# A change to a kernel

A Trainium2 kernel in Tile for eight cores. Each change is traced through the code before it is run; then its result is given, and at the end why.

## The inputs

From the reference program:

~~~python
kernel_name = 'mk_macaron_d1_jaxref_r4_38c966'
~~~

The reference program's inputs, by name, type and shape, before any split over the cores:

~~~text
L0_attn_x: bfloat16 [4, 512, 512]
L0_attn_w_in: bfloat16 [2560, 512]
L0_attn_w_out: bfloat16 [512, 512]
L0_ffn_switch_w: bfloat16 [8, 262144]
L0_ffn_switch_b: bfloat16 [8]
L0_ffn_w1: bfloat16 [8, 32, 32]
L0_ffn_b1: bfloat16 [8, 32]
L0_ffn_w2: bfloat16 [8, 32, 32]
L0_ffn_b2: bfloat16 [8, 32]
L0_ffn_w3: bfloat16 [512, 512]
L0_ffn_b3: bfloat16 [512]
~~~

## The kernel

This version passes the check below.

~~~python
import ml_dtypes
import numpy as np
import concourse.bass as bass
from concourse import mybir
from concourse.libnrt import (
    TRN2_NUM_CORES_PER_NODE as NODE,
    PhysicalAddress,
    get_dma_mask_from_physical,
    logical_to_physical_core_id,
)
BF = mybir.dt.bfloat16
F32 = mybir.dt.float32
U32 = mybir.dt.uint32
I32 = mybir.dt.int32
OP = mybir.AluOpType
AF = mybir.ActivationFunctionType
AX = mybir.AxisListType
GROUPS = [list(range(8))]
LN_EPS = 1e-5
RMS_EPS = 1.1920928955078125e-07
def input_shard_spec():
    return {}
def _constants():
    p = np.arange(128)
    ident = np.eye(128)
    same = (p[:, None] % 32 == p[None, :] % 32)
    spread = np.stack([same & (p[:, None] // 32 == c) for c in range(4)], 1).astype(np.float32)
    diag = (p[:, None] % 32 == np.arange(32)[None, :]).astype(np.float32)
    heads = np.zeros((128, 4, 32))
    for j in range(4):
        heads[p, j, 4 * j + p // 32] = 1.0
    cb = np.concatenate(
        [ident, 2 * ident, diag, heads.reshape(128, 128), spread.reshape(128, 512)], 1
    ).astype(ml_dtypes.bfloat16)
    headsT = np.tile(heads.transpose(2, 1, 0).reshape(32, 512), (4, 1)).astype(ml_dtypes.bfloat16)
    batch = (p[:, None] // 32 == np.arange(4)[None, :]).astype(np.float32)
    odd = np.broadcast_to(np.array([[0.0, 1.0]]), (128, 2))
    cf = np.concatenate([ident, batch, odd], 1).astype(np.float32)
    return cb, headsT, cf
def kernel(tc, ins, outs):
    ET = mybir.EngineType
    with tc.manual_schedule(engines={ET.PE, ET.DVE, ET.Activation, ET.SP, ET.Pool}):
        _body(tc, ins, outs)
def _body(tc, ins, outs):
    ET = mybir.EngineType
    nc = tc.nc
    x = ins["L0_attn_x"]
    w_in, w_out = ins["L0_attn_w_in"], ins["L0_attn_w_out"]
    sw, sb = ins["L0_ffn_switch_w"], ins["L0_ffn_switch_b"]
    w1, b1 = ins["L0_ffn_w1"], ins["L0_ffn_b1"]
    w2, b2 = ins["L0_ffn_w2"], ins["L0_ffn_b2"]
    w3, b3 = ins["L0_ffn_w3"], ins["L0_ffn_b3"]
    out = outs[0]
    cb_np, headsT_np, cf_np = _constants()
    cb_d = nc.inline_tensor(cb_np, name="c_bf")
    headsT_d = nc.inline_tensor(headsT_np, name="c_headsT")
    cf_d = nc.inline_tensor(cf_np, name="c_f32")
    with tc.sbuf_pool(name="c", bufs=1) as cp, tc.sbuf_pool(name="w", bufs=2) as wp, tc.psum_pool(
        name="ps", bufs=4
    ) as pp, tc.psum_pool(name="acc", bufs=3) as ap_, tc.psum_pool(name="dm", bufs=1) as dp:
        def ps(dt=F32, shape=(128, 512)):
            return pp.tile(list(shape), dt, name="ps", tag="ps")
        def acc():
            return ap_.tile([128, 512], F32, name="acc", tag="acc")
        zb = cp.tile([128, 512], BF, name="zb")
        nc.vector.memset(zb[:], 0.0)
        dum = dp.tile([128, 512], F32, name="dum")
        def keep_warm(n):
            for _ in range(n):
                nc.tensor.matmul(dum[:], zb[:, 0:128], zb[:], start=True, stop=True)
        mhalf = cp.tile([128, 8], F32, name="mhalf")
        nc.gpsimd.memset(mhalf[:], -0.5)
        econst = cp.tile([128, 8], F32, name="econst")
        nc.gpsimd.memset(econst[:], float(np.e))
        warm = cp.tile([128, 1], F32, name="warm")
        nc.gpsimd.tensor_tensor(warm[:], econst[:, 0:1], mhalf[:, 0:1], OP.pow)
        sw3 = sw[:, :].rearrange("e (s d) -> s e d", d=512)
        xs = [cp.tile([128, 2, 256], BF, name="xs%d" % g) for g in range(2)]
        ws = cp.tile([128, 8, 256], BF, name="ws")
        cf = cp.tile([128, 134], F32, name="cf")
        xr = cp.tile([128, 2, 512], BF, name="xr")
        W = cp.tile([128, 2, 8, 512], BF, name="W")
        def after(i, what):
            tc.add_manual_dep(
                i.ins, what.ins.name, mybir.DependencyInfo(mybir.DependencyClass.Sync, mybir.DependencyReason.DATA),
                reason="loads start behind an exchange")
        x_rows = x[:, :, :].rearrange("b s d -> (b s) d")
        for arm in tc.SwitchCoreId([ET.SP, ET.Activation], n=NODE):
            r = arm.logical % 8
            for g, eng in enumerate((nc.sync, nc.scalar)):
                eng.dma_start(
                    out=xs[g][:],
                    in_=x[2 * g : 2 * g + 2, r * 64 : r * 64 + 64, :].rearrange("b s (h d) -> (s h) b d", h=2))
            nc.sync.dma_start(out=cf[:], in_=cf_d[:, :])
            for h, eng in enumerate((nc.sync, nc.scalar)):
                eng.dma_start(
                    out=ws[:, 4 * h : 4 * h + 4],
                    in_=sw3[r * 64 : r * 64 + 64, 4 * h : 4 * h + 4, :].rearrange("s e (h d) -> (s h) e d", h=2))
            nc.sync.dma_start(out=xr[:], in_=x_rows[r * 256 : r * 256 + 256, :].rearrange("(t p) d -> p t d", p=128))
        nc.scalar.preload_act_table(AF.Sqrt)
        half_sp = nc.sync.partition_id() % 2
        pid = nc.vector.partition_id()
        slot = (pid // 2) * 2
        half = pid % 2
        wn = cp.tile([128, 2, 2, 32], BF, name="wn")
        nc.gpsimd.dma_start(out=wn[:, 0], in_=w1[:, :, :].rearrange("(c e) f d -> (e f) c d", c=2))
        nc.gpsimd.dma_start(out=wn[:, 1], in_=w2[:, :, :].rearrange("(c e) f d -> (e f) c d", c=2))
        rows = cp.tile([1, 2568], BF, name="rows")
        for w, b in enumerate((b1, b2)):
            nc.gpsimd.dma_start(
                out=rows[:, w * 1024 : w * 1024 + 1024].rearrange("o (e h f) -> o e h f", e=8, h=4),
                in_=b[None, :, None, :].broadcast_to([1, 8, 4, 32]))
        C = cp.tile([128, 928], BF, name="C")
        nc.gpsimd.dma_start(out=C[:], in_=cb_d[:, :])
        nc.gpsimd.dma_start(out=rows[:, 2048:2560], in_=b3[None, :])
        nc.gpsimd.dma_start(out=rows[:, 2560:2568], in_=sb[None, :])
        headsT = cp.tile([128, 4, 128], BF, name="headsT")
        nc.gpsimd.dma_start(out=headsT[:].rearrange("p a b -> p (a b)"), in_=headsT_d[:, :])
        b3row, sbrow = rows[:, 2048:2560], rows[:, 2560:2568]
        idents = cp.tile([128, 2, 128], F32, name="idents")
        for i, f in enumerate((0.5, 2.0)):
            nc.gpsimd.tensor_scalar(idents[:, i], cf[:, 0:128], f, None, OP.mult)
        identh, identd = idents[:, 0], idents[:, 1]
        identb = cp.tile([128, 128], BF, name="identb")
        nc.gpsimd.tensor_scalar(identb[:], cf[:, 0:128], 0.5, None, OP.mult)
        headsQ = cp.tile([128, 4, 4, 128], BF, name="headsQ")
        ident, ident2, DG = C[:, 0:128], C[:, 128:256], C[:, 256:288]
        HEADS = C[:, 288:416].rearrange("p (j h) -> p j h", j=4)
        SPREAD = C[:, 416:928].rearrange("p (e m) -> p e m", e=4)
        W1all = cp.tile([128, 8, 4, 32], BF, name="W1all")
        nc.vector.memset(W1all[:], 0.0)
        W2all = cp.tile([128, 8, 32], BF, name="W2all")
        ball = cp.tile([128, 2, 8], F32, name="ball")
        epst = cp.tile([128, 1], F32, name="epst")
        nc.vector.memset(epst[:], LN_EPS)
        ones1 = cp.tile([1, 128], BF, name="ones1")
        nc.vector.memset(ones1[:], 1.0)
        ones2 = cp.tile([128, 128], BF, name="ones2")
        nc.gpsimd.memset(ones2[:], 1.0)
        onesf = cp.tile([128, 128], F32, name="onesf")
        nc.vector.memset(onesf[:], 1.0)
        every = [cp.tile([128, 8, 512], BF, name="every%d" % t) for t in range(2)]
        def diag_logits(pst, nm):
            msk = wp.tile([128, 8, 32], F32, name="msk" + nm)
            nc.vector.tensor_tensor(
                msk[:], pst.rearrange("p (e m) -> p e m", e=8), DG[:, None, :].broadcast_to([128, 8, 32]), OP.mult)
            part = wp.tile([128, 8], F32, name="part" + nm)
            nc.vector.reduce_sum(part[:], msk[:], AX.X)
            return part
        class Exchange:
            def __init__(self, dst):
                self.dst = dst
                self.cm = tc.collective(replica_groups=GROUPS, shared_outs=[dst], sems=1)
                self.cc = self.cm.__enter__()
            def send(self, src):
                (recv,) = self.cc.sems
                inc = self.cc.remote_dma_broadcast_einops(self.dst, src, remote_sem=recv, repeat="R p f -> S p R f")
                self.cc.wait_inc(recv, inc, acquire=[self.dst])
                self.cm.__exit__(None, None, None)
        def transpose_token_tile(src, dst, t, ev):
            pt = ps(BF, (128, 4, 128))
            for j in range(4):
                nc.tensor.transpose(pt[:, j, :], src[:, j * 128 : (j + 1) * 128], ident)
            ev(dst[:, t], pt[:])
        def layernorms(srcs, dst, keep, st, nm, fill, then):
            mv = wp.tile([128, 2, 2], F32, name="mv" + nm)
            rs = wp.tile([128, 2], F32, name="rs" + nm)
            for t in range(2):
                w = 512 // len(srcs[t])
                for i, src in enumerate(srcs[t]):
                    nc.vector.bn_stats(st[:, t, 6 * i : 6 * i + 6], src[:, 0:w])
                    nc.scalar.copy(keep[:, t, w * i : w * i + w], src[:, 0:w])
                nc.vector.bn_aggr(mv[:, t, :], st[:, t, :])
                nc.gpsimd.tensor_tensor(rs[:, t : t + 1], mv[:, t, 1:2], mhalf[:, 0:1], OP.pow)
            fill()
            for t in range(2):
                nc.vector.tensor_scalar(dst[:, t], keep[:, t], mv[:, t, 0:1], rs[:, t : t + 1], OP.subtract, OP.mult)
                then(t)
        RW = cp.tile([128, 2, 64], BF, name="RW")
        exs = [cp.tile([128, 8], F32, name="ex%d" % i) for i in range(2)]
        never = "max_index over 8 values"
        def ffn(L, xT, fin_acc, nm, ex, early, cut, w3s=None):
            top = wp.tile([128, 8], F32, name="top" + nm)
            idx = wp.tile([128, 8], U32, name="idx" + nm)
            nc.vector.max(top[:], L[:])
            nc.vector.max_index(idx[:], top[:], L[:])
            dl = wp.tile([128, 7], F32, name="dl" + nm)
            nc.vector.tensor_scalar(dl[:], top[:, 1:8], top[:, 0:1], None, OP.subtract)
            nc.gpsimd.tensor_tensor(ex[:, 1:8], econst[:, 1:8], dl[:], OP.pow)
            early()
            def expert(k, engines):
                return nc.values_load(
                    idx[0:1, k : k + 1], engines=engines, min_val=0, max_val=7, skip_runtime_bounds_check_because=never)
            H = wp.tile([128, 2, 2, 512], BF, name="H" + nm)
            z = wp.tile([128, 2, 512], BF, name="z" + nm)
            W2 = wp.tile([128, 2, 32], BF, name="W2" + nm)
            ei, ev = [], [expert(k, [ET.DVE]) for k in range(2)]
            for t in range(2):
                for k in range(2):
                    hp = ps()
                    if t == 0:
                        ei.append(expert(k, [ET.PE, ET.Activation]))
                    nc.tensor.matmul(
                        hp[:], W1all[:, bass.ds(ei[k], 1)].rearrange("p o h f -> p (o h f)"),
                        xT[:, t].rearrange("p j m -> p (j m)"), start=True, stop=True)
                    nc.scalar.activation(H[:, t, k], hp[:], AF.Gelu, bias=ball[:, 0, bass.ds(ei[k], 1)])
            w2 = [W2all[:, bass.ds(e, 1), :].rearrange("p o d -> p (o d)") for e in ev]
            nc.vector.tensor_copy(W2[:, 0], w2[0])
            nc.vector.tensor_scalar(W2[:, 1], w2[1], ex[:, 1:2], None, OP.mult)
            sm = wp.tile([128, 1], F32, name="sm" + nm)
            nc.vector.reduce_sum(sm[:], ex[:], AX.X)
            b2s = wp.tile([128, 1], F32, name="b2s" + nm)
            nc.vector.scalar_tensor_tensor(
                b2s[:], ball[:, 1, bass.ds(ev[1], 1)], ex[:, 1:2], ball[:, 1, bass.ds(ev[0], 1)], OP.mult, OP.add)
            rsm = wp.tile([128, 1], F32, name="rsm" + nm)
            nc.vector.reciprocal(rsm[:], sm[:])
            b2g = wp.tile([128, 1], F32, name="b2g" + nm)
            nc.vector.tensor_tensor(b2g[:], b2s[:], rsm[:], OP.mult)
            xb = wp.tile([128, 2, 512], BF, name="xb" + nm)
            b2b = wp.tile([128, 128], BF, name="b2b" + nm)
            if w3s is not None:
                nc.vector.tensor_scalar(b2b[:], ones2[:], b2g[:], None, OP.mult)
            o = [None, None]
            def experts_out(t, k):
                if k == 0:
                    o[t] = ps()
                for h in range(4):
                    g = slice(32 * h, 32 * h + 32)
                    nc.tensor.matmul(
                        o[t][g, :], W2[g, k], H[g, t, k], start=(k == 0), stop=(k == 1), tile_position=(32 * h, 32 * h))
            def residual(t):
                add = xT[:, t].rearrange("p j m -> p (j m)")
                if w3s is None:
                    nc.vector.tensor_scalar(xb[:, t], add, b2g[:], None, OP.add)
                    add = xb[:, t]
                for q in range(2):
                    m = slice(256 * q, 256 * q + 256)
                    nc.vector.scalar_tensor_tensor(z[:, t, m], o[t][:, m], rsm[:], add[:, m], OP.mult, OP.add)
            def bias2(t, lo, hi):
                nc.tensor.matmul(fin_acc[t, lo][:, 0 : hi - lo], b2b[:], w3s[:, lo:hi], start=False, stop=False)
            def project(t, lo, hi):
                for j in range(4):
                    nc.tensor.matmul(
                        fin_acc[t, lo][:, 0 : hi - lo], z[:, t, j * 128 : (j + 1) * 128], w3T[:, j, lo:hi],
                        start=False, stop=(j == 3))
            if w3s is None:
                for t in range(2):
                    for k in range(2):
                        experts_out(t, k)
                    residual(t)
                for c in cut:
                    project(*c)
            else:
                for k in range(2):
                    experts_out(0, k)
                residual(0)
                experts_out(1, 0)
                for c in cut[:2]:
                    bias2(*c)
                for c in cut[:2]:
                    project(*c)
                experts_out(1, 1)
                residual(1)
                for c in cut[2:]:
                    bias2(*c)
                for c in cut[2:]:
                    project(*c)
        ev1 = cp.tile([128, 8, 8], F32, name="ev1")
        ex1 = Exchange(ev1[:])
        keep_warm(14)
        st2 = cp.tile([128, 4, 2, 6], F32, name="st2")
        mvs = cp.tile([128, 4, 2], F32, name="mvs")
        sds = cp.tile([128, 4], F32, name="sds")
        rss = cp.tile([128, 4], F32, name="rss")
        nbs = cp.tile([128, 1], F32, name="nbs")
        xsn = cp.tile([128, 4, 256], BF, name="xsn")
        P = [slice(0, 2), slice(2, 4)]
        def half_stats(b):
            nc.vector.bn_stats(st2[:, b, 0, :], xs[b // 2][:, b % 2, :])
        def other_half(g):
            nc.vector.stream_shuffle(st2[:, P[g], 1, :], st2[:, P[g], 0, :], [p ^ 1 for p in range(32)])
        def deviations(g):
            for b in range(4)[P[g]]:
                nc.vector.bn_aggr(mvs[:, b, :], st2[:, b].rearrange("p h s -> p (h s)"))
            nc.scalar.activation(sds[:, P[g]], mvs[:, P[g], 1], AF.Sqrt, bias=epst[:])
        def inverse(g):
            nc.vector.reciprocal(rss[:, P[g]], sds[:, P[g]])
        def normalise_batch(b):
            nc.vector.tensor_scalar(xsn[:, b, :], xs[b // 2][:, b % 2, :], mvs[:, b, 0:1], rss[:, b : b + 1], OP.subtract, OP.mult)
        for b in range(3):
            half_stats(b)
        other_half(0)
        half_stats(3)
        deviations(0)
        other_half(1)
        deviations(1)
        inverse(0)
        BSEL = cp.tile([128, 128], F32, name="BSEL")
        nc.vector.tensor_scalar(BSEL[:], onesf[:], cf[:, bass.ds(128 + pid // 2, 1)], None, OP.mult)
        nbs_i = nc.vector.scalar_tensor_tensor(nbs[:], mvs[:, 1, 0:1], -1.0, rss[:, 1:2], OP.mult, OP.mult)
        after(nc.sync.dma_start(out=W[:, 0, 0:4], in_=sw3[bass.ds(half_sp * 256, 128), 0:4, :]), nbs_i)
        nc.scalar.activation(xsn[:, 1, :], xs[0][:, 1, :], AF.Identity, bias=nbs[:], scale=rss[:, 1:2])
        normalise_batch(0)
        inverse(1)
        nc.vector.transpose(out=RW[:, 0, 0:32], in_=wn[:, 0, 0, :])
        for b in (2, 3):
            normalise_batch(b)
        nc.vector.transpose(out=RW[:, 0, 32:64], in_=wn[:, 1, 0, :])
        nc.vector.transpose(out=RW[:, 1, 0:32], in_=wn[:, 0, 1, :])
        nc.vector.transpose(out=RW[:, 1, 32:64], in_=wn[:, 1, 1, :])
        lps = ps()
        for dc in range(8):
            for b in range(4):
                nc.tensor.matmul(
                    lps[32 * b : 32 * b + 32, 0:256], xsn[:, b, dc * 32 : dc * 32 + 32], ws[:, :, dc * 32 : dc * 32 + 32],
                    start=(dc == 0), stop=(dc == 7), tile_position=(0, 32 * b))
        wps = ps(F32, (128, 8, 64))
        for e in range(8):
            nc.tensor.matmul(wps[:, e], SPREAD[:, e % 4], RW[:, e // 4, :], start=True, stop=True)
        for h in range(4):
            nc.scalar.copy(W1all[32 * h : 32 * h + 32, :, h, :], wps[32 * h : 32 * h + 32, :, 0:32])
        nc.scalar.copy(W2all[:], wps[:, :, 32:64])
        bps = ps()
        for e in range(16):
            nc.tensor.matmul(bps[:, e : e + 1], rows[:, e * 128 : e * 128 + 128], ones1[:, 0:1], start=True, stop=True)
        cut1 = [(0, 0, 512), (1, 0, 256), (1, 256, 512)]
        a1 = {}
        for t, lo, hi in cut1:
            a1[t, lo] = acc()
            nc.tensor.matmul(a1[t, lo][:, 0 : hi - lo], ident2, xr[:, t, lo:hi], start=True, stop=False)
            nc.tensor.matmul(a1[t, lo][:, 0 : hi - lo], ones1[:], b3row[:, lo:hi], start=False, stop=False)
        sto = cp.tile([128, 2, 6], F32, name="sto")
        mvo = cp.tile([128, 2, 2], F32, name="mvo")
        nc.vector.bn_stats(sto[:, 0, :], xr[:, 0, :])
        part1 = diag_logits(lps[:, 0:256], "1")
        ex1.send(part1[:])
        sbpad = cp.tile([1, 8, 8], BF, name="sbpad")
        nc.gpsimd.memset(sbpad[:], 0.0)
        for r in range(0, 8, 2):
            nc.gpsimd.tensor_copy(sbpad[:, r, :], sbrow)
        dz = cp.tile([128, 4, 256], F32, name="dz")
        nc.gpsimd.memset(dz[:], 0.0)
        Tt = cp.tile([128, 4, 4], F32, name="Tt")
        nc.gpsimd.memset(Tt[:], 1e-6)
        tt = cp.tile([128, 4, 3], F32, name="tt")
        two = cp.tile([128, 1], F32, name="two")
        nc.gpsimd.memset(two[:], 2.0)
        for e in exs:
            nc.gpsimd.memset(e[:, 0:1], 1.0)
        lst = [cp.tile([128, 2, 18], F32, name="lst%d" % i) for i in range(2)]
        for i, e in enumerate((4 * LN_EPS, LN_EPS)):
            nc.gpsimd.memset(lst[i][:], 0.0)
            nc.gpsimd.memset(lst[i][:, :, 14:15], 512 * e)
        nc.vector.bn_stats(sto[:, 1, :], xr[:, 1, :])
        for t in range(2):
            nc.vector.bn_aggr(mvo[:, t, :], sto[:, t, :])
        nc.vector.tensor_copy(ball[:], bps[:, 0:16].rearrange("p (w e) -> p w e", w=2))
        sdo = cp.tile([128, 2], F32, name="sdo")
        nc.scalar.activation(sdo[:], mvo[:, :, 1], AF.Sqrt, bias=epst[:])
        rso = cp.tile([128, 2], F32, name="rso")
        nc.vector.reciprocal(rso[:], sdo[:])
        xn = cp.tile([128, 2, 512], BF, name="xn")
        xT = cp.tile([128, 2, 4, 128], BF, name="xTa")
        nc.scalar.preload_act_table_set("gelu_and_others")
        def normalise(t):
            nc.vector.tensor_scalar(xn[:, t], xr[:, t], mvo[:, t, 0:1], rso[:, t : t + 1], OP.subtract, OP.mult)
        normalise(0)
        normalise(1)
        l1 = ps()
        nc.tensor.matmul(l1[:, 64:72], ones1[:], sbrow, start=True, stop=True)
        nc.tensor.matmul(l1[:, 0:64], BSEL[:], ev1[:].rearrange("p r e -> p (r e)"), start=True, stop=True)
        xT_ev = []
        for t in range(2):
            transpose_token_tile(xn[:, t], xT, t, lambda o, i: xT_ev.append((o, i)))
        nc.scalar.copy(*xT_ev[0])
        keep_warm(2)
        L1 = wp.tile([128, 8], F32, name="L1")
        e1_done = nc.vector.reduce_sum(L1[:], l1[:, 0:72].rearrange("p (r e) -> p e r", e=8), AX.X)
        w3T = cp.tile([128, 4, 512], BF, name="w3T")
        after(nc.sync.dma_start_transpose(out=w3T[:], in_=w3[:, :]), e1_done)
        winT = cp.tile([128, 5, 4, 512], BF, name="winT")
        for n in (3, 1, 2, 0, 4):
            after(nc.sync.dma_start_transpose(out=winT[:, n], in_=w_in[n * 512 : (n + 1) * 512, :]), e1_done)
        woT = cp.tile([128, 4, 512], BF, name="woT")
        after(nc.sync.dma_start_transpose(out=woT[:], in_=w_out[:, :]), e1_done)
        for e in range(4, 16, 2):
            nc.sync.dma_start(
                out=W[:, e // 8, e % 8 : e % 8 + 2], in_=sw3[bass.ds(half_sp * 256 + e // 8 * 128, 128), e % 8 : e % 8 + 2, :])
        x1T_ev = []
        ffn(L1, xT, a1, "1", exs[0], lambda: nc.vector.tensor_copy(*xT_ev[1]), cut1)
        nc.scalar.preload_act_table_set("sigmoid_and_others")
        xn2 = cp.tile([128, 2, 512], BF, name="xn2")
        x2T = cp.tile([128, 2, 4, 128], BF, name="x2T")
        x1 = cp.tile([128, 2, 512], F32, name="x1")
        a2 = {}
        def inject2(lo, hi):
            nc.tensor.matmul(a2[0, 0][:, lo:hi], identh, x1[:, 0, lo:hi], start=(lo == 0), stop=False)
        def inject2_first():
            keep_warm(2)
            a2[0, 0] = acc()
            inject2(0, 256)
            inject2(256, 384)
        def normalised2(t):
            transpose_token_tile(xn2[:, t], x2T, t, nc.vector.tensor_copy if t else nc.scalar.copy)
            if t == 0:
                inject2(384, 512)
        layernorms(
            [[a1[0, 0]], [a1[1, 0], a1[1, 256]]], xn2, x1, lst[0], "b", inject2_first, normalised2)
        xh = cp.tile([128, 2, 512], BF, name="xh")
        nc.gpsimd.tensor_copy(xh[:, 0], x1[:, 1])
        nc.gpsimd.tensor_tensor(xh[:, 1], x1[:, 1], xh[:, 0], OP.subtract)
        w3p = cp.tile([128, 2, 512], F32, name="w3p")
        w3s = cp.tile([128, 512], BF, name="w3s")
        for i in range(2):
            nc.gpsimd.tensor_tensor(w3p[:, i], w3T[:, 2 * i], w3T[:, 2 * i + 1], OP.add)
        nc.gpsimd.tensor_tensor(w3s[:], w3p[:, 0], w3p[:, 1], OP.add)
        def pair(n, h):
            b = ps(F32, (128, 2, 256))
            for jj in range(2):
                j = 2 * h + jj
                for d in range(4):
                    nc.tensor.matmul(
                        b[:, jj], winT[:, n, d, j * 128 : (j + 1) * 128], x2T[:, :, d, :], start=(d == 0), stop=(d == 3))
            return b
        def big(dt, nm):
            return cp.tile([128, 4, 256], dt, name=nm)
        aa = big(F32, "aa")
        kk, vv, kv = big(BF, "kk"), big(BF, "vv"), big(BF, "kv")
        qq, sq, gt, ng = big(BF, "qq"), big(BF, "sq"), big(BF, "gt"), big(BF, "ng")
        Pc, Pf, uu, hh = big(BF, "Pc"), big(BF, "Pf"), big(BF, "uu"), big(BF, "hh")
        gq, vg, yy = big(BF, "gq"), big(BF, "vg"), big(BF, "yy")
        S = [slice(0, 2), slice(2, 4)]
        fl = "p j m -> p (j m)"
        ch = "p j (c s) -> p (j c) s"
        evc = cp.tile([128, 8, 4], F32, name="evc")
        ms = cp.tile([128, 64], F32, name="ms")
        yb = cp.tile([128, 64], F32, name="yb")
        ybu = cp.tile([128, 64], I32, name="ybu")
        t2 = cp.tile([128, 64], F32, name="t2")
        rib = cp.tile([128, 64], BF, name="rib")
        ssp = ps()
        def rsqrt_pieces():
            yield nc.vector.tensor_scalar(ms[:], ssp[:, 0:64], 1.0 / 32, RMS_EPS, OP.mult, OP.add)
            yield nc.vector.tensor_scalar(ybu[:], ms[:].bitcast(I32), 1, None, OP.logical_shift_right)
            yield nc.vector.tensor_scalar(yb[:].bitcast(I32), ybu[:], -1.0, float(0x5F3759DF), OP.mult, OP.add)
            for it in range(2):
                yield nc.vector.tensor_tensor(t2[:], yb[:], yb[:], OP.mult)
                yield nc.vector.scalar_tensor_tensor(t2[:], t2[:], -0.5, ms[:], OP.mult, OP.mult)
                dst = yb[:] if it < 1 else rib[:]
                yield nc.vector.scalar_tensor_tensor(dst, t2[:], 1.5, yb[:], OP.add, OP.mult)
        rsq = rsqrt_pieces()
        def p_a(h):
            pa = pair(3, h)
            nc.scalar.activation(aa[:, S[h]], pa[:], AF.Sigmoid, bias=two[:])
        def p_a_first():
            pa = [ps(F32, (128, 256)) for _ in range(2)]
            for t in range(2):
                for j in range(2):
                    for d in range(4):
                        nc.tensor.matmul(
                            pa[j][:, t * 128 : t * 128 + 128], winT[:, 3, d, j * 128 : (j + 1) * 128], x2T[:, t, d, :],
                            start=(d == 0), stop=(d == 3))
            for j in range(2):
                nc.scalar.activation(aa[:, j], pa[j][:], AF.Sigmoid, bias=two[:])
        def prefix(sl):
            nc.vector.tensor_scalar(aa[:, sl], aa[:, sl], 0.6, 0.9995, OP.max, OP.min)
            nc.vector.tensor_scalar(
                dz[:, sl].rearrange(ch, c=4)[:, :, 0], aa[:, sl].rearrange(ch, c=4)[:, :, 0], 1e6, None, OP.mult)
            nc.vector.tensor_tensor_scan(
                Pc[:, sl].rearrange(fl), aa[:, sl].rearrange(fl), dz[:, sl].rearrange(fl), 0.0, OP.mult, OP.max)
        def full_prefix(h):
            tot = Pc[:, S[h]].rearrange("p j (c s) -> p j c s", c=4)[:, :, 0:3, 63]
            nc.gpsimd.tensor_scalar(tt[:, S[h]], tot, 1e-6, None, OP.mult)
            for c in range(3):
                nc.gpsimd.tensor_tensor(Tt[:, S[h], c + 1], Tt[:, S[h], c], tt[:, S[h], c], OP.mult)
            nc.gpsimd.tensor_tensor(
                Pf[:, S[h]].rearrange("p j (c s) -> p j c s", c=4), Pc[:, S[h]].rearrange("p j (c s) -> p j c s", c=4),
                Tt[:, S[h], :, None].broadcast_to([128, 2, 4, 64]), OP.mult)
        def head_sums():
            for t in range(4):
                for j in range(4):
                    nc.tensor.matmul(
                        ssp[t * 32 : t * 32 + 32, 0:64], HEADS[:, j, :], sq[:, j, t * 64 : (t + 1) * 64],
                        start=(j == 0), stop=(j == 3), tile_position=(0, t * 32))
        def p_kv(h):
            pk = pair(1, h)
            nc.scalar.activation(kk[:, S[h]], pk[:], AF.Tanh)
            pv = pair(2, h)
            nc.scalar.copy(vv[:, S[h]], pv[:])
        def p_q(h):
            pq = pair(0, h)
            nc.scalar.activation(sq[:, S[h]], pq[:], AF.Square)
            nc.scalar.copy(qq[:, S[h]], pq[:])
        def kv_product(h):
            nc.vector.tensor_tensor(kv[:, S[h]], kk[:, S[h]], vv[:, S[h]], OP.mult)
        def update(j):
            nc.vector.scalar_tensor_tensor(uu[:, j], Pc[:, j], 1.0, kv[:, j], OP.min, OP.mult)
        def scan(j):
            nc.vector.tensor_tensor_scan(hh[:, j], aa[:, j], uu[:, j], 0.0, OP.mult, OP.add)
        for g in range(4):
            nc.vector.tensor_scalar(headsQ[:, g], headsT[:], cf[:, 128 + g : 129 + g], None, OP.mult)
        p_a_first()
        p_a(1)
        for j in range(2):
            prefix(slice(j, j + 1))
        p_kv(0)
        prefix(S[1])
        kv_product(0)
        p_q(0)
        full_prefix(0)
        full_prefix(1)
        nc.gpsimd.tensor_copy(evc[:, 0, 0:1], winT[:, 4, 0, 0:1])
        nc.gpsimd.tensor_copy(evc[:, 0, 0:1], woT[:, 0, 0:1])
        ex2 = Exchange(evc[:])
        for j in range(2):
            update(j)
            scan(j)
        p_q(1)
        pk = pair(1, 1)
        nc.scalar.activation(kk[:, S[1]], pk[:], AF.Tanh)
        head_sums()
        for j in range(2, 4):
            pv = ps(F32, (128, 256))
            for d in range(4):
                nc.tensor.matmul(
                    pv[:], winT[:, 2, d, j * 128 : (j + 1) * 128], x2T[:, :, d, :], start=(d == 0), stop=(d == 3))
            nc.scalar.copy(vv[:, j], pv[:])
        def weight(j):
            nc.vector.scalar_tensor_tensor(kv[:, j], Pc[:, j], 1.0, kk[:, j], OP.min, OP.mult)
        next(rsq)
        next(rsq)
        weight(2)
        next(rsq)
        weight(3)
        next(rsq)
        nc.vector.tensor_tensor(uu[:, 2], kv[:, 2], vv[:, 2], OP.mult)
        next(rsq)
        nc.vector.tensor_tensor(uu[:, 3], kv[:, 3], vv[:, 3], OP.mult)
        next(rsq)
        scan(2)
        scan(3)
        nc.gpsimd.tensor_tensor(t2[:], yb[:], yb[:], OP.mult)
        nc.gpsimd.tensor_tensor(t2[:], t2[:], ms[:], OP.mult)
        nc.gpsimd.tensor_scalar(t2[:], t2[:], -0.5, 1.5, OP.mult, OP.add)
        nc.gpsimd.tensor_tensor(rib[:], t2[:], yb[:], OP.mult)
        hl = cp.tile([128, 4], F32, name="hl")
        nc.vector.tensor_copy(hl[:], hh[:, :, 255])
        a2[1, 0], a2[1, 256] = acc(), acc()
        def inject2_half(i):
            m = slice(256 * i, 256 * i + 256)
            for part in range(2):
                nc.tensor.matmul(a2[1, 256 * i][:, 0:256], identb[:], xh[:, part, m], start=(part == 0), stop=False)
        def p_g(h):
            pg = pair(4, h)
            nc.scalar.activation(ng[:, S[h]], pg[:], AF.Sigmoid, scale=-1.0)
            nc.scalar.activation(gt[:, S[h]], pg[:], AF.Sigmoid)
        p_g(0)
        nc.vector.tensor_tensor(vg[:, S[0]], vv[:, S[0]], ng[:, S[0]], OP.mult)
        nc.gpsimd.tensor_tensor(qq[:, S[0]], qq[:, S[0]], gt[:, S[0]], OP.mult)
        p_g(1)
        ex2.send(hl[:])
        for i in range(2):
            inject2_half(i)
        rpb = cp.tile([128, 2, 4, 128], BF, name="rpb")
        def wo(src, t, js, stop=False):
            for lo, hi in ((0, 256), (256, 512)) if t else ((0, 512),):
                for j in js:
                    nc.tensor.matmul(
                        a2[t, lo][:, 0 : hi - lo], src[:, j, t * 128 : (t + 1) * 128], woT[:, j, lo:hi],
                        start=False, stop=(stop and j == 3))
        def v_out(h):
            for t in range(2):
                wo(vg, t, (2 * h, 2 * h + 1))
        T = [slice(0, 128), slice(128, 256)]
        car = cp.tile([128, 4], F32, name="car")
        def q_gate(eng, t, js):
            eng.tensor_tensor(gq[:, js, T[t]], qq[:, js, T[t]], rpb[:, t, js], OP.mult)
        def carried(t, j):
            nc.scalar.activation(Pf[:, j, T[t]], Pf[:, j, T[t]], AF.Copy, scale=car[:, j : j + 1])
        def add_carry(t, js):
            nc.vector.tensor_tensor(hh[:, js, T[t]], hh[:, js, T[t]], Pf[:, js, T[t]], OP.add)
        def product(t, js):
            nc.vector.tensor_tensor(yy[:, js, T[t]], hh[:, js, T[t]], gq[:, js, T[t]], OP.mult)
        nc.gpsimd.tensor_tensor(qq[:, S[1]], qq[:, S[1]], gt[:, S[1]], OP.mult)
        nc.vector.tensor_tensor(vg[:, S[1]], vv[:, S[1]], ng[:, S[1]], OP.mult)
        nc.vector.tensor_scalar(
            car[:], evc[:, bass.ds(slot, 1), :].rearrange("p o f -> p (o f)"), cf[:, bass.ds(132 + half, 1)], None, OP.mult)
        def fused_carry(j):
            nc.vector.scalar_tensor_tensor(
                hh[:, j, T[0]], Pf[:, j, T[0]], car[:, j : j + 1], hh[:, j, T[0]], OP.mult, OP.add)
        fused_carry(0)
        fused_carry(1)
        for t in range(2):
            rp = ps(F32, (128, 4, 128))
            for g in range(2 * t, 2 * t + 2):
                for j in range(4):
                    nc.tensor.matmul(
                        rp[:, j, 64 * (g % 2) : 64 * (g % 2) + 64], headsQ[:, g, j, :], rib[:], start=True, stop=True)
            nc.scalar.copy(rpb[:, t], rp[:])
        v_out(0)
        v_out(1)
        q_gate(nc.gpsimd, 1, slice(0, 4))
        q_gate(nc.vector, 0, S[0])
        fused_carry(2)
        product(0, S[0])
        fused_carry(3)
        q_gate(nc.vector, 0, S[1])
        product(0, S[1])
        for j in range(4):
            carried(1, j)
        nc.scalar.preload_act_table_set("gelu_and_others")
        for h in range(2):
            add_carry(1, S[h])
        for h in range(2):
            product(1, S[h])
        for t in range(2):
            wo(yy, t, range(4), True)
        xn3 = cp.tile([128, 2, 512], BF, name="xn3")
        x2 = cp.tile([128, 2, 512], F32, name="x2")
        lp2 = ps()
        def logits2(t):
            for dc in range(16):
                q = dc % 4
                nc.tensor.matmul(
                    lp2[32 * q : 32 * q + 32, 0:256], xn3[:, t, dc * 32 : dc * 32 + 32], W[:, t, :, dc * 32 : dc * 32 + 32],
                    start=(t == 0 and dc < 4), stop=(t == 1 and dc >= 12), tile_position=(0, 32 * q))
        ev2 = cp.tile([128, 8, 8], F32, name="ev2")
        ex3 = Exchange(ev2[:])
        a3 = {}
        def inject3():
            a3[0, 0] = acc()
            nc.tensor.matmul(a3[0, 0][:, 0:256], ones1[:], b3row[:, 0:256], start=True, stop=False)
            nc.tensor.matmul(a3[0, 0][:, 0:256], identd, x2[:, 0, 0:256], start=False, stop=False)
        layernorms([[a2[0, 0]], [a2[1, 0], a2[1, 256]]], xn3, x2, lst[1], "c", inject3, logits2)
        part2 = diag_logits(lp2[:, 0:256], "2")
        ex3.send(part2[:])
        l2 = ps()
        nc.tensor.matmul(l2[:, 0:64], ones1[:], sbpad[:].rearrange("p r e -> p (r e)"), start=True, stop=False)
        x3T = cp.tile([128, 2, 4, 128], BF, name="x3T")
        for t in range(2):
            transpose_token_tile(xn3[:, t], x3T, t, nc.scalar.copy)
        for lo in (0, 256):
            a3[1, lo] = acc()
            nc.tensor.matmul(a3[1, lo][:, 0:256], identd, x2[:, 1, lo : lo + 256], start=True, stop=False)
        nc.tensor.matmul(l2[:, 0:64], onesf[:], ev2[:].rearrange("p r e -> p (r e)"), start=False, stop=True)
        for lo in (0, 256):
            nc.tensor.matmul(a3[1, lo][:, 0:256], ones1[:], b3row[:, lo : lo + 256], start=False, stop=False)
        a3[0, 256] = dp.tile([128, 512], F32, name="dum")
        nc.tensor.matmul(a3[0, 256][:, 0:256], ones1[:], b3row[:, 256:512], start=True, stop=False)
        nc.tensor.matmul(a3[0, 256][:, 0:256], identd, x2[:, 0, 256:512], start=False, stop=False)
        L2 = wp.tile([128, 8], F32, name="L2")
        nc.vector.reduce_sum(
            L2[:], l2[:, 0:64].rearrange("p (r e) -> p r e", e=8)[:, bass.ds(slot, 2), :].rearrange("p r e -> p e r"), AX.X)
        cut = [(0, 0, 256), (0, 256, 512), (1, 0, 256), (1, 256, 512)]
        ffn(L2, x3T, a3, "2", exs[1], lambda: None, cut, w3s)
        fin = cp.tile([128, 2, 512], BF, name="fin")
        for t, lo, hi in cut:
            if (t, lo) == (1, 0):
                nc.vector.tensor_scalar(fin[:, t, lo:hi], a3[t, lo][:, 0 : hi - lo], 0.5, None, OP.mult)
            else:
                nc.scalar.activation(fin[:, t, lo:hi], a3[t, lo][:, 0 : hi - lo], AF.Copy, scale=0.5)
        o_rows = out[:, :, :].rearrange("b s d -> (b s) d").rearrange("(r t p) d -> t p r d", t=2, p=128)
        r23, r56, r7 = slice(2, 4), slice(5, 7), slice(7, 8)
        r14 = slice(1, 5, 3)
        groups = [[slice(1, 3), slice(4, 7), slice(3, 8, 4)], [r14, r23, slice(5, 8)], [r14, r23, r56, r7]]
        first_sem = [0, 3, 6]
        piece = [(0, 0, 256), (0, 256, 512), (1, 0, 512)]
        def sends(rank):
            if rank < 5:
                return [(min(i, 2), *c) for i, c in enumerate(cut)]
            return [(i, *c) for i, c in enumerate(piece)]
        with tc.collective(replica_groups=GROUPS, shared_outs=[e[:] for e in every], sems=10) as cc:
            for arm in tc.SwitchCoreId([ET.Pool, ET.SP, ET.Activation], n=NODE):
                rank = arm.logical % 8
                to = logical_to_physical_core_id(arm.logical - rank, arm.node_id_4, trn_type="TRN2")
                pa = PhysicalAddress.from_phys(to)
                if rank:
                    mask = get_dma_mask_from_physical(arm.pa.phys, to)
                    for c, t, lo, hi in sends(rank):
                        g = [rank in range(8)[rs] for rs in groups[c]].index(True)
                        cc.remote_dma(
                            every[t][:, rank, lo:hi], fin[:, t, lo:hi], remote_sem=cc.sems[first_sem[c] + g],
                            pid=pa.pnc, routing_id=pa.rid, dma_engine_mask=mask)
                else:
                    cc.wait_entry_barrier(synchronizes=[])
                    for c, (t, lo, hi) in enumerate(piece):
                        for g, rs in enumerate(groups[c]):
                            n = sum(
                                bin(get_dma_mask_from_physical(
                                    logical_to_physical_core_id(arm.logical + r, arm.node_id_4, trn_type="TRN2"), to)).count("1")
                                for r in range(8)[rs] for send in sends(r) if send[0] == c)
                            cc.wait_inc(cc.sems[first_sem[c] + g], n, acquire=[every[t][:, rs, lo:hi]])
                    def store(c, g=None):
                        t, lo, hi = piece[c]
                        if g is None:
                            nc.sync.dma_start(out=o_rows[t, :, 0, :], in_=fin[:, t])
                        else:
                            rs = groups[c][g]
                            nc.sync.dma_start(out=o_rows[t, :, rs, lo:hi], in_=every[t][:, rs, lo:hi])
                    for what in (
                            (0,), (0, 0), (0, 1), (1, 0), (0, 2), (1, 1), (2,), (1, 2), (2, 0), (2, 1), (2, 2), (2, 3)):
                        store(*what)
~~~

## The check

Each version is built for the chip and then run in the instruction-level simulator with its race detector on. The run must end, and the outputs must be finite and agree with the reference within bounds. A version can fail by a data race, a semaphore race, a deadlock, NaN or inf, wrong values, a read of memory that it has not written, or a refusal by the build. The simulator fills memory that was never written with NaN and refuses most reads of bytes that still belong to an earlier tile. Tile gives a tile its slot at its first write; tiles of one tag take their slots in the order in which the code first writes them, while other ready work may be reordered; a deadlock over slots is found when the kernel is built.

## Change 1, to the kernel above

~~~diff
--- before.py
+++ after.py
@@ -581,13 +581,14 @@
             nc.vector.tensor_tensor(hh[:, js, T[t]], hh[:, js, T[t]], Pf[:, js, T[t]], OP.add)
         def product(t, js):
             nc.vector.tensor_tensor(yy[:, js, T[t]], hh[:, js, T[t]], gq[:, js, T[t]], OP.mult)
-        nc.gpsimd.tensor_tensor(qq[:, S[1]], qq[:, S[1]], gt[:, S[1]], OP.mult)
         nc.vector.tensor_tensor(vg[:, S[1]], vv[:, S[1]], ng[:, S[1]], OP.mult)
+        nc.vector.tensor_tensor(qq[:, S[1]], qq[:, S[1]], gt[:, S[1]], OP.mult)
         nc.vector.tensor_scalar(
             car[:], evc[:, bass.ds(slot, 1), :].rearrange("p o f -> p (o f)"), cf[:, bass.ds(132 + half, 1)], None, OP.mult)
         def fused_carry(j):
             nc.vector.scalar_tensor_tensor(
                 hh[:, j, T[0]], Pf[:, j, T[0]], car[:, j : j + 1], hh[:, j, T[0]], OP.mult, OP.add)
+        q_gate(nc.vector, 0, slice(0, 4))
         fused_carry(0)
         fused_carry(1)
         for t in range(2):
@@ -600,18 +601,16 @@
         v_out(0)
         v_out(1)
         q_gate(nc.gpsimd, 1, slice(0, 4))
-        q_gate(nc.vector, 0, S[0])
-        fused_carry(2)
-        product(0, S[0])
-        fused_carry(3)
-        q_gate(nc.vector, 0, S[1])
-        product(0, S[1])
+        for j in range(2, 4):
+            carried(0, j)
         for j in range(4):
             carried(1, j)
         nc.scalar.preload_act_table_set("gelu_and_others")
+        product(0, S[0])
+        add_carry(0, S[1])
+        product(0, S[1])
         for h in range(2):
             add_carry(1, S[h])
-        for h in range(2):
             product(1, S[h])
         for t in range(2):
             wo(yy, t, range(4), True)
~~~

### Trace

1. The diff, hunk by hunk.
 - Hunk 1a: the `qq[:, S[1]]` product with `gt[:, S[1]]` moves from Pool to DVE, after the `vg[:, S[1]]` product. Buffers: qq, gt.
 - Hunk 1b: `q_gate(nc.vector, 0, slice(0, 4))` is added after the definition of `fused_carry` and before `fused_carry(0)`. Buffers: gq, qq and rpb.
 - Hunk 2a: the two DVE `q_gate` calls for token tile 0, `fused_carry(2)` and `fused_carry(3)` go. ACT gets `carried(0, 2)` and `carried(0, 3)`, on Pf and car.
 - Hunk 2b: `product(0, S[0])`, `add_carry(0, S[1])` and `product(0, S[1])` come after the table preload. The two h loops merge, so add_carry and product alternate. Buffers: hh, Pf, yy, gq. No pool, tag, PSUM tile or semaphore is added.

2. Does the move of the qq product lose an order? It reads `qq[:, 2:4]`, written by ACT in `p_q(1)`, and `gt[:, 2:4]`, written by ACT in `p_g(1)`; both stand earlier. It writes in place with identical access patterns, so no partial overlap arises. All operands are bf16 in SBUF starting at partition 0, legal for DVE. Later readers are `q_gate` on DVE for tile 0 and on Pool for tile 1; both follow it in the text, and Tile adds the cross-engine wait. Pool's own product for `S[0]` is earlier, and the DVE q_gate that reads it gets a wait. Nothing is lost here.

3. Who has written the operands of the new `q_gate(nc.vector, 0, slice(0, 4))`? It expands to `eng.tensor_tensor(gq[:, js, T[t]], qq[:, js, T[t]], rpb[:, t, js], OP.mult)` with t = 0 and js = 0:4: gq[:, 0:4, 0:128], qq[:, 0:4, 0:128] and rpb[:, 0, 0:4], each 128 x 4 x 128. Shapes agree. qq is complete after step 2.

4. rpb is different. It is created by `rpb = cp.tile([128, 2, 4, 128], BF, name="rpb")`, which is only the tile() call. Its sole writer is `nc.scalar.copy(rpb[:, t], rp[:])`, inside `for t in range(2):`. In the new text the order is: the q_gate, `fused_carry(0)`, `fused_carry(1)`, then that loop. The t = 0 trip issues 8 matmuls (g = 0, 1 by j = 0..3) from headsQ and rib into rp, then writes rpb[:, 0]; t = 1 writes rpb[:, 1]. So on the first and only pass the q_gate precedes any write of rpb.

5. Could the dependency tracker place the read after the copy anyway? Dependencies are taken from the order in which instructions are traced. The read is traced first, so the later ACT copy becomes a write-after-read on the q_gate, and must wait for it. The order is thus fixed the wrong way on every schedule. Could an earlier tile supply values? The pool has `bufs=1`, the name rpb occurs once, and no other call writes it. Its 2 x 4 x 128 x 2 = 2,048 bytes per partition are unwritten, and the tile has no first write to give it a slot. The read is of memory nobody wrote.

6. Are the remaining places sound? `carried(0, j)` for j = 2, 3 scales Pf[:, j, 0:128] in place by `car[:, j : j + 1]`, after the DVE write of car. `add_carry(0, S[1])` then reads hh and Pf for j = 2, 3, tile 0. For j = 0, 1 `fused_carry` adds the same product from unscaled Pf, and `carried` never touches that part for tile 0. Each carry is therefore added once, apart from bf16 rounding of the scaled Pf.

7. Do the products have their inputs? `product(0, S[0])` follows `fused_carry(0)` and `(1)`; `product(0, S[1])` follows `add_carry(0, S[1])`. The merged loop runs add_carry(1, 0:2), product, add_carry(1, 2:4), product, on disjoint j, and the Pool gate `q_gate(nc.gpsimd, 1, slice(0, 4))` stands after the rpb copies. Only the tile-0 gate is starved. `wo(yy, 0, ...)` would carry whatever it read onward.

8. Weighing: the one fault is the DVE gate on rpb[:, 0] ahead of its only writer, certain on every schedule. The consequence downstream would be NaN through gq, yy and a2[0, 0], but the read itself is met first. Whether the build or the simulator reports it is not shown by the printed lines; the kind is a read of never-written memory. The forecast is a failure of that kind.

Verdict before the run: it reads memory that it has not written, or goes out of bounds (chance of passing: 2 in 100).

### Result

The version read memory that it had not written, or went out of bounds.

~~~text
concourse.bass_interp.WorkerFailure: Worker process crashed during simulation: 2 (exit code 1), 3 (exit code 1), 4 (exit code 1), 5 (exit code 1), 6 (exit code 1), 7 (exit code 1), 8 (exit code 1)
Worker 2 raised RuntimeError: Attempt to read data for sbuf tensor rpb_1478 (id: 103) accessed memory that's uninitialized
(The other workers' errors are in this exception's `raised`, and on stderr.)
~~~

## Trying a fix

Step 4 found this fault. The message's `sbuf tensor rpb_1478` is its rpb, which the added `q_gate(nc.vector, 0, slice(0, 4))` reads before any write. A repair must supply rpb[:, 0] first, so the same whole-tile DVE gate moves behind the rpb copies, next to the Pool gate.

~~~diff
--- before.py
+++ after.py
@@ -589,5 +589,4 @@
             nc.vector.scalar_tensor_tensor(
                 hh[:, j, T[0]], Pf[:, j, T[0]], car[:, j : j + 1], hh[:, j, T[0]], OP.mult, OP.add)
-        q_gate(nc.vector, 0, slice(0, 4))
         fused_carry(0)
         fused_carry(1)
@@ -602,4 +601,5 @@
         v_out(1)
         q_gate(nc.gpsimd, 1, slice(0, 4))
+        q_gate(nc.vector, 0, slice(0, 4))
         for j in range(2, 4):
             carried(0, j)
~~~

The gate now reads rpb[:, 0] after `nc.scalar.copy(rpb[:, t], rp[:])`, and gq for tile 0 is still complete before `product(0, S[0])`. No tile, slot or semaphore is added, and the copies need nothing from the gate, so no cycle arises. The remaining risk is numeric: Pf for j = 2, 3 of tile 0 is rounded to bf16 after scaling, as tile 1 already is. That is small against a pass. Chance of passing: 93 in 100.

The patched version passed the check.

The pass confirms that a gate placed behind the rpb copies reads written data, and that the remaining lines of the change agree with the reference within the bounds; the patched version was not run on a chip. The patch cures the fault. It gives up one part of the change: the tile-0 gate no longer stands ahead of `fused_carry(0)` and `fused_carry(1)` on DVE. The two edits were not tested apart.

## Why change 1 failed

The rule that decides the case is the check's own: a version can fail by a read of memory that it has not written. In the kernel before the change, both tile-0 gates stood after the `for t in range(2):` loop that fills rpb, and that order protected them. A chip would be harmed as well: by the code, gq for tile 0 would be formed from whatever bytes lay in rpb's place, and would reach yy and the output.

The trace in hindsight. Step 4 decided it. Step 5's account of the order, a later copy that becomes a write-after-read, fits the result, and its 2 x 4 x 128 x 2 = 2,048 bytes recount correctly. One clause of step 5 is false as written: the tile does have a first write, the copy that step 4 names, but it comes after the read; the simulator's message shows that the build accepted the tile. The result settles the doubt left in step 8, whether build or simulator reports it: the error was raised during simulation. Steps 6 and 7, on the carries and the merged loop, name no second fault; the patched version keeps those lines and passes.

To carry over. When a call to a helper such as `q_gate` is moved or added earlier, expand its operands and check that every part it reads has been written earlier in code order; here the loop that writes rpb had to stand above the call.
